# Delta-rule attention, linear attention and routed expert layers over 2048 tokens

A Trainium2 kernel in raw Bass, and a series of changes to it. Each change is traced through the code, then its result is given.

The kernel keeps the residual of 2048 tokens in `xres`, as 16 tiles of 128 rows, and runs a recurrent attention, an expert layer, a linear attention and the expert layer again. `sp` loads and stores by DMA, `pe` turns tiles and multiplies into the eight banks of `ps`, `act` and `dve` empty the banks and do the elementwise work, and `pool` forms products and issues the indirect DMAs. Each pass of `experts` normalises `xres` into `xn`, picks two experts per token, scatters 32 groups of 128 rows into `slots_x[k]`, loads 640 slots per expert into `xe`, and scatters the results into `chosen_y`. Semaphores written by hand order everything across engines. Counts run on through both passes, so the second pass waits for larger values of the same semaphores.

## The inputs

The reference program's inputs, by name, type and shape:

~~~text
L0_attn_a_x: float32 [1, 2048, 128]
L0_attn_a_Wq: float32 [128, 128]
L0_attn_a_Wk: float32 [128, 128]
L0_attn_a_Wv: float32 [128, 128]
L0_attn_a_Wbeta: float32 [128, 16]
L0_attn_a_Wg: float32 [128, 128]
L0_attn_a_Wout: float32 [128, 128]
L0_attn_a_ln_g: float32 [128]
L0_attn_a_ln_b: float32 [128]
L0_attn_b_W_qkv: float32 [384, 128]
L0_attn_b_proj: float32 [16, 8, 128]
L0_attn_b_W_out: float32 [128, 128]
L0_attn_b_b_out: float32 [128]
L0_ffn_w_g: float32 [128, 8]
L0_ffn_c_fc: float32 [8, 128, 512]
L0_ffn_c_proj: float32 [8, 512, 128]
~~~

## The kernel

This version passes the check below. Parts that the changes do not touch are left out, as marked.

~~~python
from contextlib import ExitStack
import concourse.bass as bass
from concourse import mybir
F32 = mybir.dt.float32
F32R = mybir.dt.float32r
BF16 = mybir.dt.bfloat16
I32 = mybir.dt.int32
ALU = mybir.AluOpType
ACT = mybir.ActivationFunctionType
AX_X = mybir.AxisListType.X
P = 128
TOK = 2048
D = 128
NT = TOK // P
H = 16
HD = D // H
EPS = 1e-5
BK = 512
NB = TOK // BK
TB = BK // P
QKVB = 3 * D + H
CH = 1024
NCH = TOK // CH
NSTEP = NCH * HD
ND = 4
NE = 8
FF = 4 * D
NF = FF // P
CAP = 640
NS = CAP // P
HALF = CAP // 2
KT = 2 * NT
ROW = D + 1
FAR = 65536.0
NG = 4
GH = H // NG
GR = GH * HD
STK = 3 * GR + 1
F = 128
PAIR = 2 * HD + 2
NK = 2 * NT
NQ = 8 * NB
def program(nc, x, Wq, Wk, Wv, Wbeta, Wg, Wout, ln_g, ln_b, W_qkv, proj, W_out, b_out, w_g, c_fc, c_proj, out):
    ctx = ExitStack()
    def sb(name, shape, dt=F32, stack=None):
        return (stack or ctx).enter_context(nc.sbuf_tensor(name, shape, dt))
    def sem(name):
        return ctx.enter_context(nc.semaphore(name))
    with ctx:
        ps = ctx.enter_context(nc.psum_tensor("ps", [P, 8, BK], F32))
        xres = sb("xres", [P, NT, D])
        xn = sb("xn", [P, NT, D])
        xnT = sb("xnT", [P, TOK])
        ident = sb("ident", [P, P])
        ones_bf = sb("ones_bf", [P, P], BF16)
        before_bf = sb("before_bf", [P, P], BF16)
# ... lines 57 to 73 left out
        slots_x = [nc.dram_tensor(f"slots_x{k}", [NE * CAP, ROW], F32).ap() for k in range(2)]
        chosen_y = nc.dram_tensor("chosen_y", [KT * P, D], F32).ap()
# ... lines 76 to 129 left out
            kept = sb("kept", [P, KT], F32, m)
            slot = sb("slot", [P, KT], F32, m)
            slot2 = sb("slot2", [P, KT], F32, m)
            put_at = sb("put_at", [P, KT], I32, m)
            weight = sb("weight", [P, KT], F32, m)
            rows_x = sb("rows_x", [P, KT, ROW], F32, m)
            xe = sb("xe", [P, 2, NS, ROW], F32, m)
            y_to = sb("y_to", [P, 2, NS], I32, m)
            xeT = sb("xeT", [P, 2, CAP], F32, m)
            hT = sb("hT", [P, 2, NF, CAP], F32, m)
            ye = sb("ye", [P, 2, NS * D], F32, m)
            got = sb("got", [P, KT, D], F32, m)
            projf = got[0:3 * GR, 0:NT, :].rearrange("p (g t) d -> p g (t d)", g=NG)
            m.close()
            b = mb.enter_context(ExitStack())
            part = sb("part", [P, 2, 2, TOK], F32R, b)
            expo = sb("expo", [P, 3, 2 * BK], F32, b)
            feat = sb("feat", [P, 4, 2 * BK], F32, b)
            kv_sb = sb("kv_sb", [P, 2, 2 * F], F32, b)
            at_sb = sb("at_sb", [P, 2, 2, BK], F32, b)
            den = sb("den", [P, 2, TB * 4, 2], F32, b)
            rden = sb("rden", [P, 2, TB * 4, 2], F32, b)
            att = sb("att", [P, 2, TB, D], F32, b)
            attT = sb("attT", [P, BK], F32, b)
            b.close()
        x_in = [sem(f"x_in{c}") for c in range(NB)]
        w_in = sem("w_in")
        wnat_in = sem("wnat_in")
        cproj_in = sem("cproj_in")
        cfc_in = sem("cfc_in")
        proj_in = sem("proj_in")
        zeroed = sem("zeroed")
        const_made = sem("const_made")
        sel_made = sem("sel_made")
        slots_clear, y_clear = sem("slots_clear"), sem("y_clear")
        ln_stat, ln_mv, ln_std, ln_rstd, ln_out = (sem(n) for n in ("ln_stat", "ln_mv", "ln_std", "ln_rstd", "ln_out"))
        xn_turned, xnT_ready = sem("xn_turned"), sem("xnT_ready")
        wT_mm, wT_ready = sem("wT_mm"), sem("wT_ready")
        qkv_mm, raw_ready, sq_ready, sumsq, norm_ready = (
            sem(n) for n in ("qkv_mm", "raw_ready", "sq_ready", "sumsq", "norm_ready"))
        rn_clamped, rn_ready, unit_ready, beta_ready, bk_ready = (
            sem(n) for n in ("rn_clamped", "rn_ready", "unit_ready", "beta_ready", "bk_ready"))
        qkv_turned, hi_ready, lo_ready = sem("qkv_turned"), sem("hi_ready"), sem("lo_ready")
        carry_zero = sem("carry_zero")
        krep_ready, krep_used, krep_out, product_pool, vrep_ready, update_ready = (
            sem(n) for n in ("krep_ready", "krep_used", "krep_out", "product_pool", "vrep_ready", "update_ready"))
        decay_ready, scan_done, read_ready, out_ready, oT_ready = (
            sem(n) for n in ("decay_ready", "scan_done", "read_ready", "out_ready", "oT_ready"))
        o_turned, otok_ready, gate_mm, gate_ready, nT_ready, gated_ready, y_mm = (
            sem(n) for n in ("o_turned", "otok_ready", "gate_mm", "gate_ready", "nT_ready", "gated_ready", "y_mm"))
        xres_a = sem("xres_a")
        logit_mm, logit_ready, route_step, prob_ready = (
            sem(n) for n in ("logit_mm", "logit_ready", "route_step", "prob_ready"))
        chosen_ready, count_mm, index_ready, weight_ready, scattered = (
            sem(n) for n in ("chosen_ready", "count_mm", "index_ready", "weight_ready", "scattered"))
        xe_in = [sem(f"xe_in{i}") for i in range(2)]
        ye_out = [sem(f"ye_out{i}") for i in range(2)]
        xe_turned, xeT_ready, h_mm, h_ready, ye_mm, ye_ready = (
            sem(n) for n in ("xe_turned", "xeT_ready", "h_mm", "h_ready", "ye_mm", "ye_ready"))
        rows_made, y_to_ready = sem("rows_made"), sem("y_to_ready")
        got_in = [sem(f"got_in{c}") for c in range(NB)]
        mix_first = sem("mix_first")
        gap_ready, pstklo_ready = sem("gap_ready"), sem("pstklo_ready")
        mixed = sem("mixed")
        v2_mm, k2_mm, q2_mm, v2_ready = (sem(n) for n in ("v2_mm", "k2_mm", "q2_mm", "v2_ready"))
        khi2_ready, klo2_ready, qhi2_ready, qlo2_ready = (
            sem(n) for n in ("khi2_ready", "klo2_ready", "qhi2_ready", "qlo2_ready"))
        stk_in = [sem(f"stk_in{c}") for c in range(NB)]
        pstk_ready, stk_ones, aug_made, bias_added = (
            sem(n) for n in ("pstk_ready", "stk_ones", "aug_made", "bias_added"))
        f_mm, f_exp, f_ready, kv_mm = (sem(n) for n in ("f_mm", "f_exp", "f_ready", "kv_mm"))
        kv_copied, kv_turned, kvl_ready, at_mm, at_ready = (
            sem(n) for n in ("kv_copied", "kv_turned", "kvl_ready", "at_mm", "at_ready"))
        at_turned, den_ready, rden_ready, att_ready, att_turned, attT_ready, o2_mm, xres_b = (
            sem(n) for n in ("at_turned", "den_ready", "rden_ready", "att_ready", "att_turned",
                             "attT_ready", "o2_mm", "xres_b"))
        stored = sem("stored")
        N_CONST = 6
        block = ctx.enter_context(nc.Block())
        x_t = x.rearrange("a (t p) d -> p (a t) d", p=P)
        out_t = out.rearrange("a (t p) d -> p (a t) d", p=P)
        flat = lambda ap: ap.rearrange("p a b -> p (a b)")
        @block.sync
        def _(sp):
            for c in range(NB):
                sp.dma_start(xres[:, TB * c:TB * c + TB, :], x_t[:, TB * c:TB * c + TB, :]).then_inc(x_in[c], 16)
            for n, w in enumerate((Wq, Wk, Wv)):
                sp.dma_start(wall[:, n * D:(n + 1) * D], w).then_inc(w_in, 16)
            sp.dma_start(wall[:, 3 * D:QKVB], Wbeta).then_inc(w_in, 16)
            sp.dma_start(wnat[:, 0:3, :], W_qkv.rearrange("(n p) d -> p n d", p=P)).then_inc(wnat_in, 16)
            sp.dma_start(wnat[:, 3, :], W_out).then_inc(wnat_in, 16)
            sp.dma_start(wgate[:], Wg).then_inc(w_in, 16)
            sp.dma_start(wout[:], Wout).then_inc(w_in, 16)
            sp.dma_start(lng[:], ln_g.rearrange("(p a) -> p a", a=1)).then_inc(w_in, 16)
            sp.dma_start(lnb[:], ln_b.rearrange("(p a) -> p a", a=1)).then_inc(w_in, 16)
            sp.dma_start(wg_sb[:], w_g).then_inc(w_in, 16)
            sp.dma_start(bout_all[:], b_out.unsqueeze(0).broadcast_to((P, D))).then_inc(w_in, 16)
            sp.dma_start(cproj_sb[:], c_proj.rearrange("e (c p) d -> p e c d", p=P)).then_inc(cproj_in, 16)
            sp.wait_ge(zeroed, 1)
            for k in range(2):
                for e in range(NE):
                    sp.dma_start(slots_x[k][e * CAP:(e + 1) * CAP, :].rearrange("(p s) d -> p (s d)", s=NS),
                                 flat(empty_rows[:])).then_inc(slots_clear, 16)
            for j in range(0, KT, 4):
                sp.dma_start(chosen_y[j * P:(j + 4) * P, :].rearrange("(j p) d -> p j d", p=P),
                             empty_rows[:, 0:4, 0:D]).then_inc(y_clear, 16)
            def experts(k):
                if k == 0:
                    sp.wait_ge(xres_a, NB)
                else:
                    sp.wait_ge(xres_b, NB)
                sp.dma_start(cfc_sb[:], c_fc.rearrange("e d f -> d e f")).then_inc(cfc_in, 16)
                if k == 0:
                    sp.wait_ge(zeroed, 2)
                    for r in range(3):
                        for a_ in range(GH):
                            row = GR * r + HD * a_
                            sp.dma_start(projf[row:row + HD, :, a_ * F:(a_ + 1) * F],
                                         proj.rearrange("(g a) d f -> a d g f", a=GH)[a_]).then_inc(proj_in, 16)
                sp.wait_ge(scattered, 16 * KT * (k + 1))
                for e in range(NE):
                    b = e % 2
                    if e >= 2:
                        sp.wait_ge(xe_turned, k * NE + e - 1)
                        sp.wait_ge(y_to_ready, k * NE + e - 1)
                    sp.dma_start(flat(xe[:, b, :, :]),
                                 slots_x[k][e * CAP:(e + 1) * CAP, :].rearrange("(p s) d -> p (s d)", s=NS)
                                 ).then_inc(xe_in[b], 16)
                for b in range(2):
                    sp.wait_ge(ye_out[b], 16 * NS * (NE // 2) * (k + 1))
                if k == 0:
                    sp.wait_ge(pstklo_ready, 1)
                for c in range(NB):
                    for kk in range(2):
                        j = kk * NT + TB * c
                        sp.dma_start(got[:, j:j + TB, :],
                                     chosen_y[j * P:(j + TB) * P, :].rearrange("(j p) d -> p j d", p=P)
                                     ).then_inc(got_in[c], 16)
            experts(0)
            def stack(c, n):
                for g in range(NG):
                    for r, half in enumerate((0, 1, 0)):
                        sp.dma_start(stk[GR * r:GR * (r + 1), c, g, :].bitcast(F32),
                                     part[GR * g:GR * (g + 1), n, half, c * BK:(c + 1) * BK].bitcast(F32)
                                     ).then_inc(stk_in[c], 16)
            for c in range(NB):
                sp.wait_ge(khi2_ready, c + 1)
                sp.wait_ge(klo2_ready, c + 1)
                stack(c, 0)
            for c in range(NB):
                sp.wait_ge(qhi2_ready, c + 1)
                sp.wait_ge(qlo2_ready, c + 1)
                sp.wait_ge(f_mm, 2 * TB * (c + 1))
                stack(c, 1)
            experts(1)
            sp.wait_ge(mixed, 2 * NT)
            sp.dma_start(out_t, xres[:]).then_inc(stored, 16)
            sp.wait_ge(stored, 16)
        @block.gpsimd
        def _(pool):
            pool.memset(empty_rows[:, :, 0:D], 0.0)
            pool.memset(empty_rows[:, :, D:ROW].bitcast(I32), int(FAR)).then_inc(zeroed, 1)
            for ring, free in (
                               ):
                pool.sem_inc(ring, free)
            pool.memset(ident[:], 0.0)
            pool.memset(before_bf[:], -1.0)
            pool.memset(sel_f[:], 0.0)
            for par in range(2):
                by_head = headsum[:, par, :].rearrange("p (h two) -> p h two", two=2)
                pool.memset(by_head[:, :, par], 1.0)
                pool.memset(by_head[:, :, 1 - par], 0.0)
            pool.memset(ones_bf[:], 1.0)
            pool.memset(eps_col[:], EPS)
            pool.memset(first_tile[:], 1.0)
            for e in range(NE):
                pool.memset(expert_base[:, e, :], float(CAP * e))
                pool.memset(low_first[:, :, e], float(NE - e))
            pool.memset(minus_one[:], -1.0).then_inc(const_made, 1)
            pool.wait_ge(const_made, 1)
            pool.affine_select(out=ident[:], in_=ident[:], compare_op=ALU.not_equal, fill=1.0, base=0,
                               pattern=[[-1, P]], channel_multiplier=1).then_inc(const_made, 1)
            pool.affine_select(out=before_bf[:], in_=before_bf[:], compare_op=ALU.is_ge, fill=0.0, base=0,
                               pattern=[[-1, P]], channel_multiplier=1).then_inc(const_made, 1)
            pool.affine_select(out=sel_f[:].rearrange("p i (h j) -> p i h j", j=HD),
                               in_=sel_f[:].rearrange("p i (h j) -> p i h j", j=HD),
                               compare_op=ALU.not_equal, fill=1.0, base=0,
                               pattern=[[-1, HD], [-HD, H], [0, HD]], channel_multiplier=1).then_inc(sel_made, 1)
            for par in range(2):
                by_head = headsum[:, par, :].rearrange("p (h two) -> p h two", two=2)[:, :, par]
                pool.affine_select(out=by_head, in_=by_head, compare_op=ALU.is_ge, fill=0.0, base=0,
                                   pattern=[[-HD, H]], channel_multiplier=1).then_inc(const_made, 1)
            pool.wait_ge(const_made, 5)
            for par in range(2):
                by_head = headsum[:, par, :].rearrange("p (h two) -> p h two", two=2)[:, :, par]
                pool.affine_select(out=by_head, in_=by_head, compare_op=ALU.is_ge, fill=0.0, base=HD - 1,
                                   pattern=[[HD, H]], channel_multiplier=-1)
            pool.memset(first_tile[:, :, 0:1], 0.0).then_inc(const_made, 1)
            def decay_product(n):
                pool.wait_ge(krep_out, n // 2 + 1)
                if n >= ND:
                    pool.wait_ge(scan_done, n - ND + 1)
                c = n // HD
                pool.tensor_tensor(decay[:, n % ND, :], krep_sb[:], bkT[:, c * CH:(c + 1) * CH],
                                   ALU.mult).then_inc(product_pool, 1)
            def read_product(n):
                c, i = divmod(n, HD)
                pool.wait_ge(scan_done, n + 1)
                if c:
                    pool.wait_ge(out_ready, (c - 1) * 2 + i // 4 + 1)
                pool.tensor_tensor(read[:, i, :], state[:, i, :], qT[:, c * CH:(c + 1) * CH],
                                   ALU.mult).then_inc(read_ready, 1)
            decay_product(1)
            for n in range(0, NSTEP, 2):
                if n:
                    read_product(n - 1)
                read_product(n)
                if n + 3 < NSTEP:
                    decay_product(n + 3)
            read_product(NSTEP - 1)
            def experts(k):
                if k == 0:
                    pool.wait_ge(xres_a, NB)
                else:
                    pool.wait_ge(xres_b, NB)
                if k == 0:
                    pool.memset(projf[:], 0.0).then_inc(zeroed, 1)
                pool.iota(rows_x[:, :, D].bitcast(I32), [[P, KT]], base=0, channel_multiplier=1).then_inc(rows_made, 1)
                pool.wait_ge(rows_made, 3 * (k + 1))
                pool.wait_ge(index_ready, k + 1)
                pool.wait_ge(slots_clear, 16 * NE * 2)
                for j in range(KT):
                    pool.indirect_dma_start(
                        out=slots_x[k], out_offset=bass.IndirectOffsetOnAxis(ap=put_at[:, j:j + 1], axis=0),
                        in_=rows_x[:, j, :], in_offset=None, bounds_check=NE * CAP - 1, oob_is_err=False,
                    ).then_inc(scattered, 16)
                if k == 0:
                    pool.memset(kvl[:], 0.0)
                    for a_ in range(2):
                        pool.memset(vaug[:, :, :, (HD + 1) * a_ + HD:(HD + 1) * (a_ + 1)], 1.0)
                    pool.memset(vaug[:, :, :, PAIR:32], 0.0).then_inc(aug_made, 1)
                    pool.wait_ge(aug_made, 1)
                    pool.memset(pstk[3 * GR:STK, :, :].bitcast(F32), 1.0).then_inc(stk_ones, 1)
                    pool.wait_ge(stk_ones, 1)
                    pool.memset(stk[3 * GR:STK, :, :, :].bitcast(F32), 1.0).then_inc(stk_ones, 1)
                    pool.wait_ge(stk_ones, 2)
                pool.wait_ge(y_clear, 16 * KT // 4)
                for e in range(NE):
                    b = e % 2
                    pool.wait_ge(y_to_ready, k * NE + e + 1)
                    pool.wait_ge(ye_ready, k * NE + e + 1)
                    for i in range(NS):
                        pool.indirect_dma_start(
                            out=chosen_y, out_offset=bass.IndirectOffsetOnAxis(ap=y_to[:, b, i:i + 1], axis=0),
                            in_=ye[:, b, i * D:(i + 1) * D], in_offset=None, bounds_check=KT * P - 1,
                            oob_is_err=False,
                        ).then_inc(ye_out[b], 16)
            experts(0)
            pool.wait_ge(w_in, 16 * 10)
            for t in range(NT):
                pool.wait_ge(ln_out, 3 * NT + t + 1)
                ins = pool.tensor_tensor(xres[:, t, :], xres[:, t, :], bout_all[:], ALU.add)
                if t % TB == TB - 1:
                    ins.then_inc(bias_added, 1)
            experts(1)
        @block.scalar
        def _(act):
            copy = lambda o, i: act.activation(o, i, ACT.Copy)
            def layer_norm(n):
                act.wait_ge(ln_mv, NT * (n + 1))
                act.activation(std[:], mv[:, :, 1], ACT.Sqrt, bias=eps_col[:]).then_inc(ln_std, 1)
            def turned(n):
                for c in range(NB):
                    act.wait_ge(xn_turned, NB * n + c + 1)
                    copy(xnT[:, c * BK:(c + 1) * BK], ps[:, c, :]).then_inc(xnT_ready, 1)
            act.wait_ge(const_made, N_CONST)
            layer_norm(0)
            act.wait_ge(wT_mm, 1)
            for n, w in enumerate((wqT, wkT, wvT, woT)):
                copy(w[:], ps[:, 4, n * D:(n + 1) * D]).then_inc(wT_ready, 1)
            turned(0)
            for c in range(NB):
                for t in range(TB * c, TB * c + TB):
                    act.wait_ge(qkv_mm, t + 1)
                    copy(raw[:, t, :], ps[:, 4 + t % 4, 0:QKVB]).then_inc(raw_ready, 1)
                act.wait_ge(raw_ready, TB * (c + 1))
                act.activation(squares[:, TB * c:TB * c + TB, :], raw[:, TB * c:TB * c + TB, 0:2 * D],
                               ACT.Square).then_inc(sq_ready, 1)
            for c in range(NB):
                act.wait_ge(sumsq, c + 1)
                act.activation(rnorm[:, TB * c:TB * c + TB, :], norm[:, TB * c:TB * c + TB, :],
                               ACT.Sqrt).then_inc(norm_ready, 1)
# ... lines 422 to 426 left out
            def one_minus(n):
                if n % 2:
                    act.wait_ge(product_pool, n // 2 + 1)
                else:
                    act.wait_ge(krep_used, n + 2)
                act.activation(decay[:, n % ND, :], decay[:, n % ND, :], ACT.Identity, scale=-1.0,
                               bias=1.0).then_inc(decay_ready, 1)
            def krep_copy(n):
                act.wait_ge(krep_ready, n + 1)
                if n >= 2:
                    act.wait_ge(product_pool, n // 2)
                act.activation(krep_sb[:], flat(ps[:, 0:2, :]), ACT.Copy).then_inc(krep_out, 1)
            def oT_copy(c):
                act.wait_ge(out_ready, c * 2 + 2)
                copy(oT[:, c * CH:(c + 1) * CH], flat(ps[:, 6:8, :])).then_inc(oT_ready, 1)
# ... lines 442 to 464 left out
            def stack_proj():
                act.wait_ge(proj_in, 16 * 3 * GH)
                copy(flat(pstk[0:3 * GR, :, :]), flat(projf[:])).then_inc(pstk_ready, 1)
            def experts(k, n):
# ... lines 469 to 471 left out
                for kk in range(2):
                    copy(rows_x[:, kk * NT:(kk + 1) * NT, 0:D], xn[:]).then_inc(rows_made, 1)
                act.wait_ge(gap_ready, k + 1)
                act.activation(prob[:, 0:NT], gap[:], ACT.Sigmoid).then_inc(prob_ready, 1)
# ... lines 476 to 489 left out
            def sqrt_chunk(c):
                act.wait_ge(ln_mv, 3 * NT + TB * (c + 1))
                act.activation(std[:, TB * c:TB * c + TB], mv[:, TB * c:TB * c + TB, 1], ACT.Sqrt,
                               bias=eps_col[:]).then_inc(ln_std, 1)
# ... lines 494 to 507 left out
            def feature_exp(g):
                act.wait_ge(f_mm, g + 1)
                if g >= 3:
                    act.wait_ge(f_ready, g - 2)
                act.activation(expo[:, g % 3, :], flat(ps[:, 2 * (g % 3):2 * (g % 3) + 2, :]), ACT.Exp,
                               bias=minus_one[:]).then_inc(f_exp, 1)
            def copy_at(c, gp):
                act.wait_ge(at_mm, 4 * c + 2 * gp + 2)
                if c >= 2:
                    act.wait_ge(at_turned, 2 * (c - 2) + gp + 1)
                copy(at_sb[:, c % 2, gp, :], ps[:, 6 + gp, :]).then_inc(at_ready, 1)
            def copy_attT(c):
                act.wait_ge(att_turned, c + 1)
                if c:
                    act.wait_ge(o2_mm, c)
                copy(attT[:], ps[:, 7, :]).then_inc(attT_ready, 1)
# ... lines 524 to 541 left out
        def _(dve):
            def layer_norm(n, src, dst):
# ... lines 544 to 555 left out
                for t in range(NT):
                    dve.tensor_scalar(dst[:, t, :], src[:, t, :], mv[:, t, 0:1], rstd[:, t:t + 1],
                                      ALU.subtract, ALU.mult).then_inc(ln_out, 1)
            layer_norm(0, xres, xn)
            dve.wait_ge(sel_made, 1)
            dve.tensor_copy(sel[:], sel_f[:]).then_inc(sel_made, 1)
# ... lines 562 to 593 left out
            def decay_product(n):
                c = n // HD
                dve.wait_ge(krep_ready, n + 1)
                if n >= ND:
                    dve.wait_ge(scan_done, n - ND + 1)
                dve.tensor_tensor(decay[:, n % ND, :], flat(ps[:, 0:2, :]), bkT[:, c * CH:(c + 1) * CH],
                                  ALU.mult).then_inc(krep_used, 2)
            def update(n):
                c = n // HD
                bank = flat(ps[:, 2 + 2 * (n % 2):4 + 2 * (n % 2), :])
                dve.wait_ge(vrep_ready, n + 1)
                dve.tensor_tensor(bank, bank, bkT[:, c * CH:(c + 1) * CH], ALU.mult).then_inc(update_ready, 1)
            def scan(n):
                i = n % HD
                dve.wait_ge(decay_ready, n + 1)
                dve.wait_ge(update_ready, n + 1)
                if n >= HD:
                    dve.wait_ge(read_ready, n - HD + 1)
                dve.tensor_tensor_scan(out=state[:, i, :], data0=decay[:, n % ND, :],
                                       data1=flat(ps[:, 2 + 2 * (n % 2):4 + 2 * (n % 2), :]),
                                       initial=state[:, i, CH - 1:CH], op0=ALU.mult,
                                       op1=ALU.add).then_inc(scan_done, 1)
# ... lines 616 to 633 left out
            def experts(k, n):
                if k == 0:
                    dve.wait_ge(xres_a, NB)
                else:
                    dve.wait_ge(xres_b, NB)
                    dve.wait_ge(scattered, 16 * KT)
                layer_norm(n, xres, xn)
                def link(ins):
                    steps[0] += 1
                    ins.then_inc(route_step, 1)
                    dve.wait_ge(route_step, steps[0])
# ... lines 645 to 676 left out
                def turned_in(e):
                    b = e % 2
                    s = k * NE + e
                    dve.wait_ge(xe_turned, s + 1)
                    if s >= 2:
                        dve.wait_ge(h_mm, (s - 1) * NF)
                    dve.tensor_copy(xeT[:, b, :], flat(ps[:, 0:2, :])[:, 0:CAP]).then_inc(xeT_ready, 1)
# ... lines 684 to 704 left out
                def second(t):
                    dve.wait_ge(mix_first, k * NT + t + 1)
                    dve.scalar_tensor_tensor(out=xres[:, t, :], in0=got[:, NT + t, :],
                                             scalar=weight[:, NT + t:NT + t + 1], in1=xres[:, t, :],
                                             op0=ALU.mult, op1=ALU.add).then_inc(mixed, 1)
# ... lines 710 to 717 left out
            def stats_chunk(c):
                for t in range(TB * c, TB * c + TB):
                    dve.wait_ge(mixed, t + 1)
                    dve.bn_stats(stats[:, t, :], xres[:, t, :]).then_inc(ln_stat, 1)
                for t in range(TB * c, TB * c + TB):
                    dve.wait_ge(ln_stat, 3 * NT + t + 1)
                    dve.bn_aggr(mv[:, t, :], stats[:, t, :]).then_inc(ln_mv, 1)
            def norm_chunk(c):
                tt = slice(TB * c, TB * c + TB)
                dve.wait_ge(ln_std, 3 + c + 1)
                dve.reciprocal(rstd[:, tt], std[:, tt]).then_inc(ln_rstd, 1)
                dve.wait_ge(ln_rstd, 3 + c + 1)
                for t in range(TB * c, TB * c + TB):
                    dve.tensor_scalar(xn[:, t, :], xres[:, t, :], mv[:, t, 0:1], rstd[:, t:t + 1],
                                      ALU.subtract, ALU.mult).then_inc(ln_out, 1)
            def low_part(c, n, hi_ready, lo_ready):
                cc = slice(c * BK, (c + 1) * BK)
                dve.wait_ge(hi_ready, c + 1)
                dve.tensor_tensor(part[:, n, 1, cc], ps[:, 4 + 2 * n + c % 2, :], part[:, n, 0, cc].bitcast(F32),
                                  ALU.subtract).then_inc(lo_ready, 1)
# ... lines 738 to 750 left out
            def feature(g):
                dve.wait_ge(f_exp, g + 1)
                if 4 <= g < NK + 4:
                    dve.wait_ge(kv_mm, g - 3)
                elif g >= NK + 4:
                    dve.wait_ge(at_mm, (g - NK - 4) // 2 + 1)
                dve.scalar_tensor_tensor(out=feat[:, g % 4, :], in0=expo[:, g % 3, :], scalar=1.0,
                                         in1=flat(ps[:, 2 * (g % 3):2 * (g % 3) + 2, :]), op0=ALU.min,
                                         op1=ALU.max).then_inc(f_ready, 1)
# ... lines 760 to 777 left out
            def add_b(c):
                dve.wait_ge(o2_mm, c + 1)
                dve.wait_ge(bias_added, c + 1)
                rows = flat(xres[:, c * TB:(c + 1) * TB, :])
                dve.tensor_tensor(rows, ps[:, 6, :], rows, ALU.add).then_inc(xres_b, 1)
# ... lines 783 to 806 left out
        def _(pe):
            def mm(o, lhsT, rhs, start=True, stop=True, **kw):
                return pe.matmul(o, lhsT, rhs, start=start, stop=stop, **kw)
            def turn(n, base):
                src = otok if n == 1 else xn
                for t in range(NT):
                    pe.wait_ge(ln_out, NT * base + t + 1)
                    ins = pe.transpose(ps[:, t // TB, (t % TB) * P:(t % TB + 1) * P], src[:, t, :], ident[:])
                    if t % TB == TB - 1:
                        ins.then_inc(xn_turned, 1)
            pe.wait_ge(const_made, N_CONST)
            pe.wait_ge(wnat_in, 32)
            for n in range(4):
                ins = pe.transpose(ps[:, 4, n * D:(n + 1) * D], wnat[:, n, :], ident[:])
            ins.then_inc(wT_mm, 1)
            turn(0, 0)
# ... lines 823 to 830 left out
            for c in range(NB):
# ... lines 832 to 835 left out
                for n in range(4):
                    for t in range(TB):
                        tile = TB * c + t
                        src = (raw[:, tile, D:2 * D], raw[:, tile, 2 * D:3 * D], raw[:, tile, 0:D], bk[:, tile, :])[n]
                        ins = pe.transpose(ps[:, 4 * (c % 2) + n, t * P:(t + 1) * P], src, ident[:])
                    ins.then_inc(qkv_turned, 1)
            pe.wait_ge(hi_ready, 4 * NB)
            pe.wait_ge(lo_ready, 2 * NB)
            pe.wait_ge(sel_made, 2)
            def repeat(n, bank, hi, lo, done):
                c, i = divmod(n, HD)
                for h in range(2):
                    cols = slice(c * CH + h * BK, c * CH + (h + 1) * BK)
                    mm(ps[:, bank + h, :], sel[:, i, :], hi[:, cols], stop=False)
                    ins = mm(ps[:, bank + h, :], sel[:, i, :], lo[:, cols], start=False)
                ins.then_inc(done, 1)
            def repeat_k(n):
                if n % 2:
                    pe.wait_ge(krep_used, n + 1)
                elif n:
                    pe.wait_ge(krep_out, n // 2)
                repeat(n, 0, khi, klo, krep_ready)
            def repeat_v(n):
                if n >= 2:
                    pe.wait_ge(scan_done, n - 1)
                repeat(n, 2 + 2 * (n % 2), vhi, vlo, vrep_ready)
            def sum_rows(c, par):
                pe.wait_ge(read_ready, c * HD + 4 * par + 4)
                if par == 0 and c:
                    pe.wait_ge(oT_ready, c)
                for h in range(2):
                    for im in range(4):
                        ins = mm(ps[32 * im:32 * im + 32, 6 + h, :], headsum[:, par, :],
                                 read[:, 4 * par + im, h * BK:(h + 1) * BK], start=par == 0, stop=par == 1,
                                 tile_position=(0, 32 * im))
                ins.then_inc(out_ready, 1)
            repeat_k(0)
            repeat_v(0)
            repeat_k(1)
            repeat_v(1)
            repeat_k(2)
            for n in range(0, NSTEP - 2, 2):
                repeat_k(n + 3)
                repeat_v(n + 2)
                if n + 4 < NSTEP:
                    repeat_k(n + 4)
                repeat_v(n + 3)
                if n >= HD and n % HD == 2:
                    sum_rows(n // HD - 1, 1)
                if n % HD == 4:
                    sum_rows(n // HD, 0)
            sum_rows(NCH - 1, 1)
            pe.wait_ge(scan_done, NSTEP)
            pe.wait_ge(oT_ready, NCH)
            for c in range(NB):
                mm(ps[:, 4 + c, :], wgate[:], xnT[:, c * BK:(c + 1) * BK]).then_inc(gate_mm, 1)
            for c in range(NB):
                for t in range(TB):
                    tile = TB * c + t
                    ins = pe.transpose(ps[:, c, t * P:(t + 1) * P], oT[:, tile * P:(tile + 1) * P], ident[:])
                ins.then_inc(o_turned, 1)
            pe.wait_ge(otok_ready, NB)
            turn(1, 1)
            pe.wait_ge(gate_ready, NB)
            for c in range(NB):
                pe.wait_ge(gated_ready, c + 1)
                for t in range(TB):
                    ins = mm(ps[:, 4 + c, t * P:(t + 1) * P], gated[:, (TB * c + t) * P:(TB * c + t + 1) * P], wout[:])
                ins.then_inc(y_mm, 1)
            def experts(k, n):
                turn(n, n)
                if k:
                    pe.wait_ge(ye_ready, k * NE)
                for t in range(NT):
                    pe.wait_ge(xnT_ready, (n - 1 if n < 2 else n - 1) * NB + t // TB + 1)
                    ins = mm(ps[:, 4, t * NE:(t + 1) * NE], xnT[:, t * P:(t + 1) * P], wg_sb[:])
                ins.then_inc(logit_mm, 1)
                pe.wait_ge(chosen_ready, k + 1)
                mm(ps[:, 5, 0:NE * KT], ones_bf[:], chosen_bf[:])
                mm(ps[:, 5, NE * KT:2 * NE * KT], before_bf[:], chosen_bf[:]).then_inc(count_mm, 1)
                pe.wait_ge(cproj_in, 16)
                pe.wait_ge(cfc_in, 16 * (k + 1))
                def turn_in(e):
                    b = e % 2
                    s = k * NE + e
                    pe.wait_ge(xe_in[b], 16 * (s // 2 + 1))
                    if s:
                        pe.wait_ge(xeT_ready, s)
                    for i in range(NS):
                        ins = pe.transpose(ps[:, i // TB, (i % TB) * P:(i % TB + 1) * P], xe[:, b, i, 0:D], ident[:])
                    ins.then_inc(xe_turned, 1)
                turn_in(0)
                for e in range(NE):
                    b = e % 2
                    s = k * NE + e
                    pe.wait_ge(xeT_ready, s + 1)
                    for f in range(NF):
                        if s * NF + f >= 2:
                            pe.wait_ge(h_ready, s * NF + f - 1)
                        for a_ in range(2):
                            ins = mm(ps[:, 2 + 2 * (f % 2) + a_, 0:HALF], cfc_sb[:, e, f * P:(f + 1) * P],
                                     xeT[:, b, a_ * HALF:(a_ + 1) * HALF])
                        ins.then_inc(h_mm, 1)
                    if e + 1 < NE:
                        turn_in(e + 1)
                    if s:
                        pe.wait_ge(ye_ready, s)
                    for i in range(NS):
                        for f in range(NF):
                            if i == 0:
                                pe.wait_ge(h_ready, s * NF + f + 1)
                            ins = mm(ps[:, 6 + i // TB, (i % TB) * P:(i % TB + 1) * P],
                                     hT[:, b, f, i * P:(i + 1) * P], cproj_sb[:, e, f, :],
                                     start=f == 0, stop=f == NF - 1)
                    ins.then_inc(ye_mm, 1)
            experts(0, 2)
            def turn_chunk(c):
                if c >= 2:
                    pe.wait_ge(xnT_ready, 2 * NB + c - 1)
                for t in range(TB * c, TB * c + TB):
                    pe.wait_ge(ln_out, 3 * NT + t + 1)
                    ins = pe.transpose(ps[:, c % 2, (t % TB) * P:(t % TB + 1) * P], xn[:, t, :], ident[:])
                ins.then_inc(xn_turned, 1)
            def project(c):
                cc = slice(c * BK, (c + 1) * BK)
                pe.wait_ge(xnT_ready, 2 * NB + c + 1)
                if c >= 2:
                    pe.wait_ge(v2_ready, c - 1)
                for t in range(TB * c, TB * c + TB):
                    ins = mm(ps[:, 2 + c % 2, (t % TB) * P:(t % TB + 1) * P], xnT[:, t * P:(t + 1) * P], wvT[:])
                ins.then_inc(v2_mm, 1)
                if c >= 2:
                    pe.wait_ge(klo2_ready, c - 1)
                mm(ps[:, 4 + c % 2, :], wkT[:], xnT[:, cc]).then_inc(k2_mm, 1)
                if c >= 2:
                    pe.wait_ge(qlo2_ready, c - 1)
                mm(ps[:, 6 + c % 2, :], wqT[:], xnT[:, cc]).then_inc(q2_mm, 1)
            turn_chunk(0)
            for c in range(NB):
                project(c)
                if c + 1 < NB:
                    turn_chunk(c + 1)
            def key_features(s):
                t, gp = divmod(s, 2)
                c = t // TB
                pe.wait_ge(stk_in[c], 16 * 3 * NG)
                if s >= 3:
# ... lines 983 to 987 left out
            def two_heads(u):
                gp, j = divmod(u, 4)
                a_, half = divmod(j, 2)
                return [(gp, a_, 2 * half + x) for x in range(2)]
            def query_features(v):
                c, u = divmod(v, 8)
                pe.wait_ge(stk_in[c], 2 * 16 * 3 * NG)
                pe.wait_ge(f_ready, NK + v - 2)
                for x, (gp, a_, cg) in enumerate(two_heads(u)):
                    g, w = divmod(8 * gp + 2 * cg + a_, GH)
                    ins = mm(ps[:, 2 * ((NK + v) % 3) + x, :], pstk[:, g, w * F:(w + 1) * F], stk[:, c, g, :])
                ins.then_inc(f_mm, 1)
            def key_values(s):
                t, gp = divmod(s, 2)
                pe.wait_ge(f_ready, s + 1)
                for cg in range(4):
                    ins = mm(ps[32 * cg:32 * cg + 32, 6 + gp, 0:2 * F], vaug[:, t, 4 * gp + cg, :],
                             feat[:, s % 4, cg * 2 * F:(cg + 1) * 2 * F], start=t == 0, stop=t == NT - 1,
                             tile_position=(0, 32 * cg))
                ins.then_inc(kv_mm, 1)
# ... lines 1008 to 1022 left out
            for gp in range(2):
                for a_ in range(2):
                    n = 2 * gp + a_
                    ins = pe.transpose(ps[:, 6, n * P:(n + 1) * P], kv_sb[:, gp, a_ * F:(a_ + 1) * F], ident[:])
            ins.then_inc(kv_turned, 1)
            def attend(v):
# ... lines 1029 to 1040 left out
            def turn_at(c, gp):
                pe.wait_ge(at_ready, 2 * c + gp + 1)
                for t in range(TB):
                    ins = pe.transpose(ps[:, 6 + gp, t * P:(t + 1) * P], at_sb[:, c % 2, gp, t * P:(t + 1) * P], ident[:])
                ins.then_inc(at_turned, 1)
            def turn_att(c):
                pe.wait_ge(att_ready, 2 * c + 2)
                for t in range(TB):
                    ins = pe.transpose(ps[:, 7, t * P:(t + 1) * P], att[:, c % 2, t, :], ident[:])
                ins.then_inc(att_turned, 1)
            def out_b(c):
                pe.wait_ge(attT_ready, c + 1)
                for t in range(TB):
                    ins = mm(ps[:, 6, t * P:(t + 1) * P], attT[:, t * P:(t + 1) * P], woT[:])
                ins.then_inc(o2_mm, 1)
# ... lines 1056 to 1078 left out
_INS = ["L0_attn_a_x", "L0_attn_a_Wq", "L0_attn_a_Wk", "L0_attn_a_Wv", "L0_attn_a_Wbeta", "L0_attn_a_Wg",
        "L0_attn_a_Wout", "L0_attn_a_ln_g", "L0_attn_a_ln_b", "L0_attn_b_W_qkv", "L0_attn_b_proj",
        "L0_attn_b_W_out", "L0_attn_b_b_out", "L0_ffn_w_g", "L0_ffn_c_fc", "L0_ffn_c_proj"]
def kernel(**inputs):
# ... lines 1083 to 1087 left out
    for name in _INS:
        a = np.ascontiguousarray(inputs[name])
        arrays["in_" + name] = a
        args.append(nc.dram_tensor("in_" + name, a.shape, mybir.dt.from_np(a.dtype), kind="ExternalInput").ap())
    out = nc.dram_tensor("out_0", (1, TOK, D), F32, kind="ExternalOutput").ap()
# ... lines 1093 to 1096 left out
~~~

## The check

Each version is built for the chip and then run in the instruction-level simulator with its race detector on. The run must end, and the outputs must be finite and agree with the reference within bounds. A version can fail by a data race (a PSUM bank conflict among them), a semaphore race, a deadlock, NaN or inf, wrong values, a read of memory that it has not written, or a refusal by the build. The simulator fills memory that was never written with NaN and refuses most reads of bytes that still belong to an earlier tile.

## Change 1, to the kernel above

~~~diff
--- before.py
+++ after.py
@@ -182,6 +182,7 @@
             sem(n) for n in ("logit_mm", "logit_ready", "route_step", "prob_ready"))
         chosen_ready, count_mm, index_ready, weight_ready, scattered = (
             sem(n) for n in ("chosen_ready", "count_mm", "index_ready", "weight_ready", "scattered"))
+        scatter_issued = sem("scatter_issued")
         xe_in = [sem(f"xe_in{i}") for i in range(2)]
         ye_out = [sem(f"ye_out{i}") for i in range(2)]
         xe_turned, xeT_ready, h_mm, h_ready, ye_mm, ye_ready = (
@@ -289,9 +290,6 @@
         def _(pool):
             pool.memset(empty_rows[:, :, 0:D], 0.0)
             pool.memset(empty_rows[:, :, D:ROW].bitcast(I32), int(FAR)).then_inc(zeroed, 1)
-            for ring, free in (
-                               ):
-                pool.sem_inc(ring, free)
             pool.memset(ident[:], 0.0)
             pool.memset(before_bf[:], -1.0)
             pool.memset(sel_f[:], 0.0)
@@ -363,6 +361,8 @@
                         out=slots_x[k], out_offset=bass.IndirectOffsetOnAxis(ap=put_at[:, j:j + 1], axis=0),
                         in_=rows_x[:, j, :], in_offset=None, bounds_check=NE * CAP - 1, oob_is_err=False,
                     ).then_inc(scattered, 16)
+                    if j >= KT - 8:
+                        pool.sem_inc(scatter_issued, 1)
                 if k == 0:
                     pool.memset(kvl[:], 0.0)
                     for a_ in range(2):
@@ -924,6 +924,12 @@
                     for i in range(NS):
                         ins = pe.transpose(ps[:, i // TB, (i % TB) * P:(i % TB + 1) * P], xe[:, b, i, 0:D], ident[:])
                     ins.then_inc(xe_turned, 1)
+                for j in range(KT - 8, KT):
+                    pe.wait_ge(scatter_issued, 8 * k + j - KT + 9)
+                    for _ in range(9):
+                        pe.transpose(ps[:, 6, 0:P], xn[:, 0, :], ident[:])
+                for _ in range(20):
+                    pe.transpose(ps[:, 6, 0:P], xn[:, 0, :], ident[:])
                 turn_in(0)
                 for e in range(NE):
                     b = e % 2
~~~

The change adds a semaphore `scatter_issued`, which `pool` raises after issuing each of the last eight scatters and on which `pe` paces extra transposes of `xn[:, 0, :]` into `ps[:, 6, 0:P]`, and drops an empty loop. Two things are to be checked: whether bank 6 of `ps` holds nothing still to be read when those transposes write, and whether `scatter_issued` reaches each awaited value in both passes.

Ahead of the block, `turn(n, n)` on `pe` waits for `ln_out` from `layer_norm(n, xres, xn)`, which `dve` starts behind `dve.wait_ge(xres_a, NB)` or `dve.wait_ge(xres_b, NB)`. In the first pass bank 6 last held a quarter of the `wout` product, which the finished `xres` already contains. In the second, `add_b` reads `ps[:, 6, :]` and raises `xres_b` itself, once for each of four chunks. The next writer is `pe`, with `start=f == 0`, and the Trainium skill's PSUM page says its writes land in issue order. Bank 6 is free, and the extra outputs have no reader.

`KT` is 32, so `j` runs from 24 to 31 and the awaited values are 1 to 8, then 9 to 16. `pool.sem_inc(scatter_issued, 1)` runs for the same eight `j` in each pass, on one engine. `logit_mm` and `count_mm` are issued before the block, and the scatter loop has no wait inside, so `pool` reaches every increment. The dropped loop ran over an empty tuple.

Verdict: it passes the check.

Result: the version passed the check.

## Change 2, on top of change 1

~~~diff
--- before.py
+++ after.py
@@ -924,12 +924,6 @@
                     for i in range(NS):
                         ins = pe.transpose(ps[:, i // TB, (i % TB) * P:(i % TB + 1) * P], xe[:, b, i, 0:D], ident[:])
                     ins.then_inc(xe_turned, 1)
-                for j in range(KT - 8, KT):
-                    pe.wait_ge(scatter_issued, 8 * k + j - KT + 9)
-                    for _ in range(9):
-                        pe.transpose(ps[:, 6, 0:P], xn[:, 0, :], ident[:])
-                for _ in range(20):
-                    pe.transpose(ps[:, 6, 0:P], xn[:, 0, :], ident[:])
                 turn_in(0)
                 for e in range(NE):
                     b = e % 2
~~~

The change removes from `pe` the paced transposes into `ps[:, 6, 0:P]` and their waits on `scatter_issued`, while `pool` goes on raising that semaphore. Two things are to be checked: whether `turn_in(0)` and the matmuls after it still have every wait they need without the removed block, and whether the increments of `scatter_issued` are harmless with no engine waiting on them.

`turn_in(0)` begins with `pe.wait_ge(xe_in[b], 16 * (s // 2 + 1))`, which is 16 for `s` = 0 and 80 for `s` = 8. `sp` issues those loads behind `sp.wait_ge(scattered, 16 * KT * (k + 1))`, at 512 and 1024, so all 32 scatters of the pass have finished by then. That is later than the issue of any of them, so the removed waits ordered nothing that `xe_in` does not order. Banks 0 and 1, which `turn_in(0)` writes, were covered by the `xnT_ready` waits of the logit matmuls. The later matmuls keep `xeT_ready` at `s + 1`, `h_ready`, and `ye_ready` at `s`. The removed transposes fed no reader, and bank 6 is restarted by `start=f == 0`.

`pool.sem_inc(scatter_issued, 1)` runs eight times a pass and leaves the semaphore at 16. An increment does not wait, so `pool` goes on to its `y_clear` wait and to the scatters into `chosen_y` as before.

Verdict: it passes the check.

Result: the version passed the check.

## Change 3, on top of change 1

~~~diff
--- before.py
+++ after.py
@@ -925,7 +925,7 @@
                         ins = pe.transpose(ps[:, i // TB, (i % TB) * P:(i % TB + 1) * P], xe[:, b, i, 0:D], ident[:])
                     ins.then_inc(xe_turned, 1)
                 for j in range(KT - 8, KT):
-                    pe.wait_ge(scatter_issued, 8 * k + j - KT + 9)
+                    pe.wait_ge(scattered, 16 * (k * KT + j + 1))
                     for _ in range(9):
                         pe.transpose(ps[:, 6, 0:P], xn[:, 0, :], ident[:])
                 for _ in range(20):
~~~

The change makes the extra transposes on `pe` wait for `scattered` at `16 * (k * KT + j + 1)` in place of `scatter_issued`. Two things are to be checked: whether the last eight scatters can complete without `pe` going past these waits, and whether each awaited value of `scattered` stands for a definite set of finished scatters while others may be in flight.

`pool` issues 32 scatters per pass in `for j in range(KT)`, with no wait inside the loop. What `pe` gives to the routing, `logit_mm` and `count_mm`, is issued before the new waits. The scatters therefore finish while `pe` stands still, and the first pass brings `scattered` to 512, the largest value awaited there. No circle arises at this place.

Every scatter adds 16 to the one semaphore. At `j` = 24 in the first pass `pe` waits for 16 * 25 = 400, which is 25 scatters out of 32. All 32 may be in flight, so 400 can come from `j` = 0 to 24, or from `j` = 7 to 31 with the first seven unfinished. The Trainium skill's DMA page says that transfers in flight on one semaphore can fill each other's count. The value names no definite set, which the race detector refuses.

A chip would not be harmed, since the transposes read only `xn[:, 0, :]` and `ident`. The wait is a semaphore race all the same.

Verdict: it fails with a semaphore race.

Result: the version failed with a semaphore race.

~~~text
SemaphoreRace: PE (I-3236) waits for semaphore $164 scattered >= 400, which can be met by Pool (I-408) (incremented it to 16), Pool (I-411) (incremented it to 32), Pool (I-414) (incremented it to 48), Pool (I-417) (incremented it to 64), Pool (I-420) (incremented it to 80), Pool (I-423) (incremented it to 96), Pool (I-426) (incremented it to 112), Pool (I-429) (incremented it to 128), Pool (I-432) (incremented it to 144), Pool (I-435) (incremented it to 160), Pool (I-438) (incremented it to 176), Pool (I-441) (incremented it to 192), Pool (I-444) (incremented it to 208), Pool (I-447) (incremented it to 224), Pool (I-450) (incremented it to 240), Pool (I-453) (incremented it to 256), Pool (I-456) (incremented it to 272), Pool (I-459) (incremented it to 288), Pool (I-462) (incremented it to 304), Pool (I-465) (incremented it to 320), Pool (I-468) (incremented it to 336), Pool (I-471) (incremented it to 352), Pool (I-474) (incremented it to 368), Pool (I-477) (incremented it to 384), Pool (I-480) (incremented it to 400) and also by Pool (I-429) (incremented it to 128), Pool (I-432) (incremented it to 144), Pool (I-435) (incremented it to 160), Pool (I-438) (incremented it to 176), Pool (I-441) (incremented it to 192), Pool (I-444) (incremented it to 208), Pool (I-447) (incremented i [cut]
~~~

## Change 4, to the kernel above

~~~diff
--- before.py
+++ after.py
@@ -924,6 +924,12 @@
                     for i in range(NS):
                         ins = pe.transpose(ps[:, i // TB, (i % TB) * P:(i % TB + 1) * P], xe[:, b, i, 0:D], ident[:])
                     ins.then_inc(xe_turned, 1)
+                for j in range(KT - 8, KT):
+                    pe.wait_ge(scattered, 16 * (k * KT + j + 1))
+                    for _ in range(9):
+                        pe.transpose(ps[:, 6, 0:P], xn[:, 0, :], ident[:])
+                for _ in range(20):
+                    pe.transpose(ps[:, 6, 0:P], xn[:, 0, :], ident[:])
                 turn_in(0)
                 for e in range(NE):
                     b = e % 2
~~~

The change adds to `pe`, before `turn_in(0)`, transposes of `xn[:, 0, :]` into `ps[:, 6, 0:P]`, paced by waits on `scattered` for each of the last eight scatters. Two things are to be checked: whether each awaited value of `scattered` identifies which scatters have finished, and whether every earlier reader of bank 6 of `ps` is done before the transposes write it.

Each scatter in `for j in range(KT)` carries `.then_inc(scattered, 16)`, and `pool` issues all 32 of a pass without a wait between them. The first new wait has `k` = 0 and `j` = 24, so its value is 16 * (24 + 1) = 400. That equals 25 finished scatters while 32 may be in flight. The first 25 can supply it, and so can the last 25, with `j` = 0 to 6 still moving. The Trainium skill's DMA page warns that increments of a later transfer can satisfy a wait meant for an earlier one. So 400 identifies no fixed set of scatters, and the race detector rejects the wait.

Bank 6 is not where it breaks. `turn(n, n)` waits for a norm that `dve` starts behind `xres_a` or `xres_b` at `NB`, and `add_b` raises `xres_b` with its read of `ps[:, 6, :]`. The transposes read only `xn[:, 0, :]` and `ident` and their outputs have no reader, so a chip would compute the same values; the rule on semaphores alone is broken.

Verdict: it fails with a semaphore race.

Result: the version failed with a semaphore race.

~~~text
SemaphoreRace: PE (I-3220) waits for semaphore $164 scattered >= 400, which can be met by Pool (I-408) (incremented it to 16), Pool (I-411) (incremented it to 32), Pool (I-414) (incremented it to 48), Pool (I-417) (incremented it to 64), Pool (I-420) (incremented it to 80), Pool (I-423) (incremented it to 96), Pool (I-426) (incremented it to 112), Pool (I-429) (incremented it to 128), Pool (I-432) (incremented it to 144), Pool (I-435) (incremented it to 160), Pool (I-438) (incremented it to 176), Pool (I-441) (incremented it to 192), Pool (I-444) (incremented it to 208), Pool (I-447) (incremented it to 224), Pool (I-450) (incremented it to 240), Pool (I-453) (incremented it to 256), Pool (I-456) (incremented it to 272), Pool (I-459) (incremented it to 288), Pool (I-462) (incremented it to 304), Pool (I-465) (incremented it to 320), Pool (I-468) (incremented it to 336), Pool (I-471) (incremented it to 352), Pool (I-474) (incremented it to 368), Pool (I-477) (incremented it to 384), Pool (I-480) (incremented it to 400) and also by Pool (I-429) (incremented it to 128), Pool (I-432) (incremented it to 144), Pool (I-435) (incremented it to 160), Pool (I-438) (incremented it to 176), Pool (I-441) (incremented it to 192), Pool (I-444) (incremented it to 208), Pool (I-447) (incremented i [cut]
~~~
